# A change to a kernel

A Trainium2 kernel in raw Bass. Each change is traced through the code before it is run; then its result is given, and at the end why.

## The inputs

From the reference program:

~~~python
kernel_name = 'mk_decoder_preln_d1_seqx_r8_85ac7c'
~~~

The reference program's inputs, by name, type and shape:

~~~text
x: float32 [4, 256, 128]
ctx_1024: float32 [4, 1601, 128]
mask_Bx1xSxS2_ff0: float32 [4, 1, 256, 1601]
L0_attn_w_qkv: float32 [3072, 128]
L0_attn_w_proj: float32 [128, 1024]
L0_attn_b_proj: float32 [128]
L0_xattn_wo_w: float32 [128, 128]
L0_xattn_wo_b: float32 [128]
L0_ffn_Wgate: float32 [128, 8]
L0_ffn_bgate: float32 [8]
L0_ffn_W1: float32 [8, 128, 256]
L0_ffn_b1: float32 [8, 256]
L0_ffn_W2: float32 [8, 128, 256]
L0_ffn_b2: float32 [8, 256]
L0_ffn_Wg: float32 [8, 256, 256]
L0_ffn_bg: float32 [8, 256]
L0_ffn_Wl: float32 [8, 256, 256]
L0_ffn_bl: float32 [8, 256]
L0_ffn_W3: float32 [8, 256, 128]
L0_ffn_b3: float32 [8, 128]
~~~

## The kernel

This version passes the check below. Parts that the changes do not touch are left out, as marked.

~~~python
import concourse.bass as bass
from concourse import mybir
from contextlib import ExitStack
F32 = mybir.dt.float32
BF16 = mybir.dt.bfloat16
I16 = mybir.dt.int16
I32 = mybir.dt.int32
U32 = mybir.dt.uint32
ALU = mybir.AluOpType
ACT = mybir.ActivationFunctionType
AX = mybir.AxisListType
B, S, D = 4, 256, 128
T = B * S
NT = T // 128
S2 = 1601
KT = (S2 + 127) // 128
KFULL = S2 // 128
KTAIL = S2 - KFULL * 128
H, DH = 16, 64
HP = H // 2
XD = D // H
HG = H // 4
NE, FF = 8, 256
NG = 2 * HG
# ... lines 25 to 29 left out
OUT_TILES = ((0, S // 128), (S // 128, NT - S // 128), (NT - S // 128, NT))
LATER = (S // 128, NT)
FFN_TILES = ((0, NT - S // 128), (NT - S // 128, NT))
# ... lines 33 to 41 left out
DENSE_AT = tuple(range(5, 15))
GROUPS = B * HG
STEPS = KT * GROUPS
PAIRS = STEPS
# ... lines 46 to 48 left out
TAIL_AT = 4
UNITS = tuple(range(TAIL_AT)) + (KT - 1,) + tuple(range(TAIL_AT, KT - 1))
FINISH = (4, 7, 9)
def event_of(n):
    return 2 * (n // 3) + (n % 3 == 2)
EVENTS = event_of(2 * STEPS - 1) + 1
def halves(e):
    return (3 * (e // 2) + 2,) if e % 2 else (3 * (e // 2), 3 * (e // 2) + 1)
def pairs_at(e):
    return range(LEAD + 3 * e // 4, LEAD + 3 * (e + 1) // 4)
def maxima_with(p):
    s, i = divmod(p - KT, KT)
    return s if i == TAIL_AT and 0 <= s < GROUPS else None
def finish_at(e):
    for b in range(B - 1):
        late = e - event_of(2 * KT * HG * (b + 1) - 1)
        if late in FINISH:
            return b, FINISH.index(late)
    return None
def slot_table():
    order = []
    def pair_of_chunks(p):
        if p < PAIRS or maxima_with(p) is not None:
            order.append(("chunks", p))
    for p in range(LEAD):
        pair_of_chunks(p)
    for e in range(EVENTS):
        for p in pairs_at(e):
            pair_of_chunks(p)
        if finish_at(e):
            order.append(("finish",) + finish_at(e))
    order += [("finish", B - 1, piece) for piece in range(3)]
    table = {key: n for n, key in enumerate(order)}
    for s in range(GROUPS):
        table["maxima", s] = table["chunks", KT * (s + 1) + TAIL_AT]
    return table
SLOT = slot_table()
QUERIES_AT = (15, 17, 17)
PROJECT_AT = (2, 3, 4)
# ... lines 88 to 95 stand in the diff
    def step(self, ins):
        self.n += 1
        ins.then_inc(self.sem, 1)
        self.eng.wait_ge(self.sem, self.base + self.n)
    def later(self, ins):
        self.n += 1
        ins.then_inc(self.sem, 1)
    def join(self):
        self.eng.wait_ge(self.sem, self.base + self.n)
    def repetition(self, start, i, steps):
        self.base, self.n = start + i * steps, 0
    def after(self, start, repetitions, steps):
        assert self.n == steps, (self.n, steps)
        self.base, self.n = start + repetitions * steps, 0
def wait(eng, semaphore, value):
    if not isinstance(value, int) or value > 0:
        eng.wait_ge(semaphore, value)
def settle(eng, tally, i):
    if not isinstance(i, int):
        eng.sem_inc(tally, 1)
def batch_of(hp, b, steps):
    n = b + steps
    return (hp, n) if 0 <= n < B else (hp + 1, n - B) if n >= B else (hp - 1, n + B)
def repeat(eng, count, body):
    body(0)
    with eng.Fori(1, count - 1) as i:
        body(i)
    body(count - 1)
def decoder_layer(nc, x, ctx_in, mask, w_qkv, w_proj, b_proj, wo_w, wo_b, Wgate, bgate,
                  W1, b1, W2, b2, Wg, bg, Wl, bl, W3, b3, out):
    stack = ExitStack()
    with stack:
# ... lines 128 to 134 left out
        acc = x_in
# ... lines 136 to 141 left out
        xnT = sb("xnT", [128, T])
        stats = sb("stats", [128, NT, 6])
        meanvar = sb("meanvar", [128, NT, 2])
        var_eps = sb("var_eps", [128, NT])
        std = sb("std", [128, NT])
        rstd = sb("rstd", [128, NT])
# ... lines 148 to 154 left out
        wgate = sb("wgate", [128, NE])
# ... lines 156 to 172 left out
        gate = sb("gate", [128, NT, NE])
# ... lines 174 to 179 left out
        earlier = sb("earlier", [128, 128], BF16)
# ... lines 181 to 196 left out
        region_b = sb("region_b", [128, 2 * S2 + KT * D + KT * VCOLS + HP * S])
# ... lines 198 to 203 left out
        v_next = cut(region_b, KT * D).rearrange("p (t d) -> p t d", t=KT)
        v_aug = cut(region_b, KT * VCOLS).rearrange("p (t c) -> p t c", t=KT)
# ... lines 206 to 208 left out
        raw_0 = cut(q_words, KT * D).rearrange("p (t d) -> p t d", t=KT)
# ... lines 210 to 226 left out
        assert at <= 2 * S2 + KT * D + KT * VCOLS + HP * S
# ... lines 228 to 252 left out
        v_odd = cut(region_p, KT * (H * VW + 32 - VW)).rearrange("p (t c) -> p t c", t=KT)
        xoT = cut(region_p, HG * S).rearrange("p (g q) -> p g q", g=HG)
# ... lines 255 to 291 left out
        pair = [stack.enter_context(nc.psum_tensor(f"pair{i}", [128, 1024], F32)) for i in range(4)]
# ... lines 293 to 310 left out
        shift_loaded = sem("shift_loaded")
# ... lines 312 to 370 left out
        slot_done = sem("slot_done")
# ... lines 372 to 383 left out
        x2_made = sem("x2_made")
        gate_mm = sem("gate_mm")
# ... lines 386 to 398 left out
        copies_made = sem("copies_made")
# ... lines 400 to 419 left out
        w_rows = w_qkv.rearrange("(c h e) d -> e h c d", c=3, h=HP)
        mask_tiles = mask.rearrange("b a (t p) k -> (b a) t p k", p=128)
        CTX_ORDER = (0, 2, 3, 1)
        ctx_home = ((raw_0, raw_0[:, KFULL, :]), (raw_2, tail_2), (raw_3, tail_3), (v_next, v_next[:, KFULL, :]))
        def ctx_load(eng, b, home, signal):
            whole, tail = home
            eng.dma_start(whole[:, 0:KFULL, :],
                          ctx_in[b, 0:KFULL * 128, :].rearrange("(t p) d -> p t d", p=128)).then_inc(signal, 16)
            eng.dma_start(tail[0:KTAIL, :], ctx_in[b, KFULL * 128:S2, :]).then_inc(signal, 16)
        def half_of(h):
            return h // 2, h % 2 * 1024, (1024, S2 - 1024)[h % 2], pair[1 if h < 2 else 2]
        y_tiles = ydisp[0:2 * T, :].rearrange("(k t p) d -> k p t d", k=2, p=128)
        def half_load(eng, half):
            tiles = slice(half * NT // 2, (half + 1) * NT // 2)
            for u in range(RING_Y):
                eng.wait_ge(ydisp_written[u], 16 * len(range(u, NBLK, RING_Y)))
            for k in range(2):
                eng.dma_start(ytok[:, k, tiles, :], y_tiles[k, :, tiles, :]).then_inc(ytok_loaded[half], 16)
        def half_store(eng, half):
            tiles = slice(half * NT // 2, (half + 1) * NT // 2)
            eng.wait_ge(y_added[half], 1)
            eng.dma_start(out_tiles[:, tiles, :], acc[:, tiles, :]).then_inc(out_written, 16)
        def half_add(eng, half, signal):
            tiles = slice(half * NT // 2, (half + 1) * NT // 2)
            eng.wait_ge(ytok_loaded[half], 32)
            eng.wait_ge(acc_made, 1)
            eng.tensor_tensor(acc[:, tiles, :], acc[:, tiles, :], ytok[:, 0, tiles, :], ALU.add).then_inc(signal, 1)
            eng.wait_ge(signal, 1)
            eng.tensor_tensor(acc[:, tiles, :], acc[:, tiles, :], ytok[:, 1, tiles, :], ALU.add).then_inc(y_added[half], 1)
        up_bank = (pair[0][:, 0:512], pair[0][:, 512:1024])
        gl_bank = (pair[1][:, 0:512], pair[1][:, 512:1024])
        xT_bank, y_bank = pair[2][:, 512:640], pair[3][:, 512:640]
        bias_bank = pair[0][:, 800:800 + 8 * NE]
        rank_bank, total_bank = pair[1][:, 512:512 + NT * NE], (pair[0][:, 768:768 + NE], pair[3][:, 512:512 + NE])
        xn_later = xn[:, slice(*LATER), :].rearrange("p t (h a d) -> p (t h) a d", a=2, d=XD)
        def later_rows(p):
            return qnat_123.rearrange("p t h (a r) -> p (t h) a r", a=2)[:, :, :, 8 * p:8 * p + 8]
        @block.sync
        def _(sp):
            sp.dma_start(x_in[:, :, :], x_tiles).then_inc(x_loaded, 16)
            sp.dma_start(wnat[:, 0, :, :], w_rows[:, 0, :, :]).then_inc(wnat_loaded[0], 16)
            sp.dma_start(x1[:, :, :].rearrange("p t d -> p (t d)"), w_proj).then_inc(wproj_loaded, 16)
            ctx_load(sp, CTX_ORDER[0], ctx_home[0], ctx_loaded[0])
            for a in range(2):
                sp.dma_start(xo[:, :].rearrange("o (g a e) -> o a g e", g=HG, a=2)[:, a, :, :],
                             wo_w.rearrange("o (a g e) -> o a g e", a=2, g=HG)[:, a, :, :]).then_inc(small_loaded, 16)
            sp.dma_start(bproj_bc[:, :], b_proj.partition_broadcast(128)).then_inc(small_loaded, 16)
            sp.dma_start(wob_bc[:, :], wo_b.partition_broadcast(128)).then_inc(small_loaded, 16)
            sp.dma_start(bgate_bc[:, :], bgate.partition_broadcast(128)).then_inc(small_loaded, 16)
            sp.dma_start(wgate[:, :], Wgate).then_inc(small_loaded, 16)
            sp.dma_start(b3_sb[:, :], b3).then_inc(small_loaded, 16)
            sp.dma_start(wnat[:, 1, :, :], w_rows[:, 1, :, :]).then_inc(wnat_loaded[1], 16)
            for k in range(1, B):
                ctx_load(sp, CTX_ORDER[k], ctx_home[k], ctx_loaded[k])
                sp.dma_start(wnat[:, 2:HP, k - 1, :], w_rows[:, 2:HP, k - 1, :]).then_inc(wnat_loaded[2], 16)
            def image_store(k):
                sp.wait_ge(cast_made, 6 * (k + 1))
                for p, (i, j) in enumerate(PRODUCTS):
                    for a in range(2):
                        sp.dma_start(kimg[CTX_ORDER[k], 64 * a + 8 * p:64 * a + 8 * p + 8, :, :].rearrange("d h k -> h d k"),
                                     kparts[64 * a:64 * a + 64, k % 2, j, :]).then_inc(kimg_written[k % 2], 16)
            def ones_load(u):
                for a in range(2):
                    sp.dma_start(kstack[64 * a + SHIFT:64 * a + SROWS, u, :, :],
                                 ones.unsqueeze(1).broadcast_to([SROWS - SHIFT, HP, S2])).then_inc(ones_loaded, 16)
            for k in range(B):
# ... lines 486 to 492 left out
            def shift_load(s):
                b, g = divmod(s, HG)
                sp.wait_ge(slot_done, SLOT["maxima", s] + 1)
# ... lines 496 to 498 left out
            for s in range(GROUPS):
                shift_load(s)
            sp.wait_ge(mclamp_made, 2 * B)
            for j in range(NBLK):
                if j in (0, AHEAD):
                    part = j // AHEAD
                    sp.wait_ge(table_made, 1 + part)
                    sp.wait_ge(dispatched[part], 32 * (FFN_TILES[part][1] - FFN_TILES[part][0]))
# ... lines 507 to 515 left out
        def _(pool):
# ... lines 517 to 528 left out
            def move_values(nat, home, signal):
                for rows, tiles in ((128, slice(0, KFULL)), (KTAIL, slice(KFULL, KT))):
# ... lines 531 to 546 left out
            def pads_store(first, end):
                pool.dma_start(xdisp[first * 128:end * 128, 0:D + 1].rearrange("(n p) c -> p n c", p=128),
                               pad_row.unsqueeze(1).broadcast_to([128, end - first, D + 1])).then_inc(pads_written, 16)
# ... lines 550 to 590 left out
            def split_maxima(s):
                pool.wait_ge(nmax_made, s + 1)
                if s >= 2:
                    pool.wait_ge(slot_done, SLOT["maxima", s - 2] + 1)
# ... lines 595 to 618 left out
            for k in range(2):
                pool.iota(xrow[:, :, k, D + 1].bitcast(I32), pattern=[[128, NT]], base=k * T, channel_multiplier=1).then_inc(copies_made, 1)
            def experts_load():
                pool.wait_ge(shift_loaded, 32 * (GROUPS - 1))
                last = event_of(2 * KT * HG * (B - 1) - 1)
                pool.wait_ge(st_mm, last + 1)
                pool.wait_ge(xpv_mm, KT * HG * (B - 1))
# ... lines 626 to 632 left out
            for s in range(1, GROUPS):
                split_maxima(s)
                if s == GROUPS - 2:
                    experts_load()
                b, g = divmod(s, HG)
                if 1 <= b < B - 1 and g == 0:
                    pool.wait_ge(st_mm, event_of(2 * KT * HG * b - 1) + 1)
# ... lines 640 to 644 left out
                if b + 1 < B and g == 2:
                    if b:
                        pool.wait_ge(v_loaded, 32 * b)
                        pool.wait_ge(xpv_mm, KT * HG * b)
# ... lines 649 to 652 left out
            def dispatch(part):
                tiles = slice(*FFN_TILES[part])
                pool.wait_ge(xn_made, 4 + part)
                pool.tensor_copy(xrow[:, tiles, 1, 0:D], xrow[:, tiles, 0, 0:D]).then_inc(copies_made, 1)
                pool.wait_ge(copies_made, 3 + part)
                pool.wait_ge(slots_made, 1 + part)
                for t in range(*FFN_TILES[part]):
# ... lines 660 to 672 left out
        def _(pe):
# ... lines 674 to 679 left out
            def ctx_transposes(h):
# ... lines 681 to 684 left out
                elif h:
                    pe.wait_ge(qkv_rounded, 3 * (h - 1) + 3)
                for t in (range(0, 8), range(8, KT))[h % 2]:
# ... lines 688 to 693 left out
            def ctx_subtract(h, i):
                k, first, size, home = half_of(h)
# ... lines 696 to 698 left out
                for c in range(0, size, 512):
                    end = min(c + 512, size)
                    last = pe.matmul(home[:, c:end], negb, kparts[:, k % 2, i, first + c:first + end],
# ... lines 702 to 717 left out
            def project_qk(hp, c):
# ... lines 719 to 726 left out
                for n in range(2):
                    last = pe.matmul(qkv_home(hp, c)[:, n * 512:(n + 1) * 512], wT[:, c * 128:(c + 1) * 128],
                                     xnT[:, n * 512:(n + 1) * 512], start=True, stop=True)
                last.then_inc(qkv_mm, 1)
            def project_v(hp):
                pe.wait_ge(qkv_rounded, 3 * hp + 2 if hp else 1)
                for t in range(NT):
                    last = pe.matmul(qkv_home(hp, 2)[:, t * 128:(t + 1) * 128], xnT[:, t * 128:(t + 1) * 128],
                                     wT[:, 256:384], start=True, stop=True)
                last.then_inc(qkv_mm, 1)
            def dots(hp, b):
# ... lines 738 to 741 left out
                for h in range(2):
                    rows = slice(64 * h, 64 * h + 64)
# ... lines 744 to 789 left out
            def head_pair(hp):
                first, last = hp == 0, hp == HP - 1
                half = hp + 2 if hp + 2 < 2 * B else None
                for b in range(B):
# ... lines 794 to 800 left out
                    if half is not None and b == 2:
                        ctx_transposes(half)
                    if half is not None and b == 3:
                        ctx_subtract(half, 0)
                    if b < 2 and not last:
                        project_qk(hp + 1, b)
                    if (b or not first) and (b != 2 or last):
                        attn_values(*batch_of(hp, b, -1))
                    if half is not None and b == 3:
                        ctx_subtract(half, 1)
# ... lines 811 to 848 left out
            def chunks(p, masked):
                n, s, c, home = SLOT["chunks", p], p // KT, UNITS[p % KT], pair[SLOT["chunks", p] % 2]
                b, g = divmod(s, HG)
# ... lines 852 to 856 left out
                wait(pe, slot_done, n - 1)
# ... lines 858 to 866 left out
                if c < KT - 1:
# ... lines 868 to 879 left out
            def pair_of_chunks(p, masked):
                if p < PAIRS:
                    chunks(p, masked)
                elif maxima_with(p) is not None:
                    wait(pe, slot_done, SLOT["chunks", p] - 1)
                    maxima_T(maxima_with(p), pair[SLOT["chunks", p] % 2]).then_inc(slot_full, 1)
            def tile_scores(e, masked):
                wait(pe, expt_made, e - 1)
                for n in halves(e):
                    s, t = divmod(n // 2, KT)
# ... lines 890 to 893 left out
                for j in range(2):
                    for n in halves(e):
                        (s, t), a = divmod(n // 2, KT), n % 2
                        b, g = divmod(s, HG)
                        rows = 128 if t < KFULL else KTAIL
                        keys = slice(t * 128, t * 128 + rows)
# ... lines 900 to 909 left out
            def tile_values(m):
                s, t = divmod(m, KT)
                b, g = divmod(s, HG)
# ... lines 913 to 917 left out
                pe.wait_ge(expt_made, event_of(2 * m + 1) + 1)
                for j in range(2):
                    for a in range(2):
                        n, h = 2 * m + a, 2 * a + j
                        c, k = VW * (HP * a + 2 * g + j), n % 3 * CHUNK + j * S
                        last = pe.matmul(pair[3][32 * h:32 * h + 32, 512 + s % 2 * S:512 + (s % 2 + 1) * S],
                                         v_heads[b % 2][0:rows, t, c:c + 32], pT[0:rows, n // 3 % 2, k:k + S],
                                         start=(t == 0), stop=(t == KT - 1))
                last.then_inc(xpv_mm, 1)
            def finish_tiles(b, piece, home):
                n = SLOT["finish", b, piece]
                wait(pe, slot_done, n - 1)
                if piece == 0:
                    pe.wait_ge(xoT_made, HG * (b + 1))
                    for t in range(2):
                        for g in range(HG):
# ... lines 934 to 936 left out
                elif piece == 1:
                    pe.wait_ge(slot_done, SLOT["finish", b, 0] + 1)
                    for t in range(2):
                        last = pe.transpose(home[:, t * 128:(t + 1) * 128], cnat[:, t, :], ident[:, :])
                    last.then_inc(slot_full, 1)
                else:
                    pe.wait_ge(slot_done, SLOT["finish", b, 1] + 1)
                    for t in range(2):
                        last = pe.matmul(home[:, t * 128:(t + 1) * 128], cT[:, t * 128:(t + 1) * 128], woT[:, :],
                                         start=True, stop=True)
                    last.then_inc(slot_full, 1)
            def cross_attention(masked):
                for p in range(LEAD):
                    if p in PROJECT_AT:
                        t = 5 + PROJECT_AT.index(p)
                        project_out(1 if t < OUT_TILES[1][1] else 2, (t, t + 1))
                    pair_of_chunks(p, masked)
                    if p in DENSE_AT:
                        dense(pair[3][:, 512:1024])
                    for b in range(1, B):
                        if QUERIES_AT[b - 1] == p:
                            queries_T(b, pair[2 + (b + 1) % 2])
                pe.wait_ge(qstack_made, B)
                tile_scores(0, masked)
                for e in range(EVENTS + 1):
                    if e + 1 < EVENTS:
                        tile_scores(e + 1, masked)
                    for m in range(STEPS):
                        if event_of(2 * m + 1) == e - 1:
                            tile_values(m)
                    if e < EVENTS:
                        for p in pairs_at(e):
                            pair_of_chunks(p, masked)
                        if finish_at(e):
# ... lines 971 to 977 stand in the diff
                    if e == RANK_AT:
                        ranks(0)
                        totals(0)
            def gates(part):
                pe.wait_ge(xnT_made, 2 + part)
                for t in range(*FFN_TILES[part]):
                    last = pe.matmul(pair[1][:, t * NE:(t + 1) * NE], xnT[:, t * 128:(t + 1) * 128], wgate[:, :],
                                     start=True, stop=True)
                last.then_inc(gate_mm, 1)
            def ranks(part):
                first, end = FFN_TILES[part]
                pe.wait_ge(consts_made, 1)
                pe.wait_ge(member_made, 1 + part)
                bank = rank_bank.rearrange("p (t e) -> p t e", t=NT)
                pe.matmul(bank[:, first:end, :], earlier[:, :], member[:, first:end, :], start=True, stop=True)
                for i in range(end - 1):
                    then = max(first, i + 1)
                    last = pe.matmul(bank[:, then:end, :], all_ones[:, :],
                                     member[:, i, :].unsqueeze(1).broadcast_to([128, end - then, NE]),
                                     start=False, stop=True, skip_group_check=True)
                last.then_inc(rank_mm, 1)
            def totals(part):
                bank, end = total_bank[part], FFN_TILES[part][1]
                for t in range(end):
                    last = pe.matmul(bank, all_ones[:, :], member[:, t, :], start=(t == 0), stop=(t == end - 1))
                last.then_inc(total_mm, 1)
            def biases_T():
                pe.wait_ge(experts_loaded, 16 * 9)
                for f in range(2):
                    last = pe.transpose(bias_bank[:, f * 4 * NE:(f + 1) * 4 * NE], bias_nat[0:4 * NE, f * 128:(f + 1) * 128],
                                        ident[0:4 * NE, 0:4 * NE])
                last.then_inc(bias_rows_T, 1)
            def last_finish():
                finish_tiles(B - 1, 0, pair[2])
                finish_tiles(B - 1, 1, pair[3][:, 0:256])
                biases_T()
                finish_tiles(B - 1, 2, pair[3][:, 256:512])
            pe.wait_ge(flag_made, 1)
            flag = pe.value_load(mask_flag[0:1, :].bitcast(U32))
            with pe.If(flag == 0):
# ... lines 1018 to 1022 left out
            xn_transposes(5, pair[2], FFN_TILES[1])
# ... lines 1024 to 1092 left out
        def _(act):
            def ctx_cast(h, i):
                k, first, size, home = half_of(h)
# ... lines 1096 to 1101 left out
                act.activation(kparts[:, k % 2, i, first:first + size], home[:, 0:size], ACT.Copy).then_inc(cast_made, 1)
            def std_of(n, tiles=(0, NT)):
                act.wait_ge(var_made, n)
                act.activation(std[:, slice(*tiles)], var_eps[:, slice(*tiles)], ACT.Sqrt).then_inc(std_made, 1)
# ... lines 1106 to 1139 left out
            xn_move(1, xnT[:, :], pair[2][:, :])
# ... lines 1141 to 1153 left out
            def head_pair(hp):
                first, last = hp == 0, hp == HP - 1
                half = hp + 2 if hp + 2 < 2 * B else None
                for b in range(B):
# ... lines 1158 to 1160 left out
                    if b or not first:
                        attn_move(*batch_of(hp, b, -1))
                    if half is not None and b == 3:
                        ctx_cast(half, 1)
# ... lines 1165 to 1170 left out
                    if half is not None and b >= 2:
                        ctx_cast(half, 0 if b == 2 else 2)
# ... lines 1173 to 1194 left out
            for t in range(*LATER):
                last = act.activation(xn[:, t, :].rearrange("p (h a d) -> p a h d", a=2, d=XD),
                                      x1[:, t, :].rearrange("p (a h d) -> p a h d", a=2, d=XD),
                                      ACT.Identity, scale=rstd[:, t:t + 1], bias=nbias[:, t:t + 1])
# ... lines 1199 to 1214 left out
            def tile_exp(e):
                first, last = halves(e)[0], halves(e)[-1]
                rows = 128 if first // 2 % KT < KFULL or last // 2 % KT < KFULL else KTAIL
                k, size = first % 3 * CHUNK, CHUNK * (last + 1 - first)
# ... lines 1219 to 1221 left out
                act.activation(pT[0:rows, first // 3 % 2, k:k + size], home[0:rows, 0:size], ACT.Exp).then_inc(expt_made, 1)
            def group_move(s):
                act.wait_ge(xpv_mm, KT * (s + 1))
                if s >= HG:
                    act.wait_ge(slot_full, SLOT["finish", s // HG - 1, 0] + 1)
                act.activation(xoT[:, s % HG, :], pair[3][:, 512 + s % 2 * S:512 + (s % 2 + 1) * S], ACT.Copy).then_inc(xoT_made, 1)
            def weights_exp(part):
                tiles = slice(*FFN_TILES[part])
                act.wait_ge(gdiff_made, 1 + part)
                act.activation(gw[:, tiles, 1], gw[:, tiles, 0], ACT.Exp).then_inc(gexp_made, 1)
            for e in range(EVENTS):
                tile_exp(e)
                for s in range(GROUPS - 1):
                    if e == event_of(2 * KT * (s + 1) - 1) + 1:
                        group_move(s)
                if e == WEIGHTS_AT:
                    weights_exp(0)
                if e == XNT_AT + 2:
                    xn_move(2, xnT[:, 0:128 * FFN_TILES[0][1]], pair[0][:, 0:128 * FFN_TILES[0][1]])
            group_move(GROUPS - 1)
# ... lines 1242 to 1244 left out
            std_of(4, FFN_TILES[1])
            xn_move(3, xnT[:, 128 * FFN_TILES[1][0]:T], pair[2][:, 0:T - 128 * FFN_TILES[1][0]])
# ... lines 1247 to 1261 left out
                               scale=xblk[:, j % RING_X, D:D + 1]).then_inc(yblk_made, 1)
            def stage_up(j):
                if j in (0, AHEAD):
                    act.wait_ge(table_made, 1 + j // AHEAD)
                expert[j] = act.value_load(table[0:1, 1, j:j + 1], min_val=0, max_val=NE - 1)
                wait(act, up_mm, j - 1)
                act.activation(staged[:, j % 2, 0:2 * FF], w12[:, bass.ds(expert[j] * (2 * FF), 2 * FF)],
                               ACT.Copy).then_inc(wup_staged, 1)
            def stage_gl(j):
                wait(act, gl_mm, j - 1)
                act.activation(staged[:, j % 2, 2 * FF:6 * FF], wgl[:, bass.ds(expert[j] * (4 * FF), 4 * FF)],
                               ACT.Copy).then_inc(wgl_staged, 1)
            act.wait_ge(experts_loaded, 16 * 9)
            expert = [None] * NBLK
            stage_up(0)
            block_move(0)
            stage_gl(0)
            for j in range(NBLK + 2):
                if j + 1 < NBLK:
                    block_move(j + 1)
                    stage_up(j + 1)
                if j >= 2:
                    y_move(j - 2)
                if 1 <= j <= NBLK:
                    gate_silu(j - 1)
                if j + 1 < NBLK:
                    stage_gl(j + 1)
            act.wait_ge(comb_T, 1)
            act.activation(combT[:, :, :].rearrange("e t p -> e (t p)"), pair[0][0:NE, :], ACT.Copy).then_inc(combT_made, 1)
            half_load(act, 1)
            half_store(act, 1)
# ... lines 1293 to 1299 stand in the diff
                chain.step(dve.tensor_scalar(root.bitcast(I32), var_eps[:, cut_].bitcast(I32), 1, None, ALU.logical_shift_right))
# ... lines 1301 to 1310 stand in the diff
                chain.step(last)
            def norm_var(tiles):
                for t in range(*tiles):
                    last = dve.bn_aggr(meanvar[:, t, :], stats[:, t, :])
                chain.step(last)
                cut_ = slice(*tiles)
                return dve.tensor_scalar(var_eps[:, cut_], meanvar[:, cut_, 1], LN_EPS, None, ALU.add)
            def norm_apply(n, src, tiles):
                for t in range(*tiles):
                    out_, in_ = xn[:, t, :] if n < 4 else xrow[:, t, 0, 0:D], src[:, t, :]
                    if n == 2:
                        out_, in_ = out_.rearrange("p (h a d) -> p a h d", a=2, d=XD), in_.rearrange("p (a h d) -> p a h d", a=2, d=XD)
                    last = dve.tensor_scalar(out_, in_, meanvar[:, t, 0:1], rstd[:, t:t + 1], ALU.subtract, ALU.mult)
                last.then_inc(xn_made, 1)
            def norm_inverse(root, tiles):
                dve.wait_ge(std_made, root)
                return dve.reciprocal(rstd[:, slice(*tiles)], std[:, slice(*tiles)])
            def layer_norm(n, root, src, tiles=(0, NT), meanwhile=None):
                norm_stats(src, tiles)
                norm_var(tiles).then_inc(var_made, 1)
                if meanwhile:
                    meanwhile()
                chain.step(norm_inverse(root, tiles))
                norm_apply(n, src, tiles)
            def truncate(out_, floor16):
                return dve.scalar_tensor_tensor(out_, floor16, 0.0, floor16, ALU.is_lt, ALU.add)
            dve.wait_ge(x_loaded, 16)
            layer_norm(1, 1, x_in)
            dve.wait_ge(small_loaded, 16 * 7)
            chain.step(dve.tensor_scalar(bproj_fx[:, :], bproj_bc[:, :], FXP * NUDGE, -0.5, ALU.mult, ALU.add))
            def make_qkv(hp, c):
# ... lines 1342 to 1372 left out
            def mask_probe(u, slot, half):
                dve.wait_ge(probe_loaded[slot], 16 * (u + 1) if slot else 16)
                keys = slice(0, S2 // 2) if half == 0 else slice(S2 // 2, S2)
                home = mask_hi[:, bass.ds(2 * u + half, 1)] if slot and not isinstance(u, int) else mask_hi[:, 2 * u + half:2 * u + half + 1]
# ... lines 1377 to 1381 left out
            def head_pair(hp):
                chain.repetition(start, hp, steps)
                first, last = (isinstance(hp, int) and hp == end for end in (0, HP - 1))
                for b in range(B):
# ... lines 1386 to 1394 left out
                    if b or not first:
# ... lines 1396 to 1401 left out
                    if b == 0 and not first:
                        make_qkv(hp, 2)
                    if b >= 2 and not first and not last:
# ... lines 1405 to 1407 left out
                    if b == 2 and last:
                        for half in range(2):
                            mask_probe(HP - 2, 1, half)
            repeat(dve, HP, head_pair)
            chain.after(start, HP, steps)
            def out_floor(c):
                first, end = OUT_TILES[c]
                floor16 = qkv16[:, 0, 128 * first:128 * end].rearrange("p (t d) -> p t d", t=end - first)
                dve.wait_ge(proj_mm, c + 1)
                dve.scalar_tensor_tensor(floor16, out_home[c].rearrange("p (t d) -> p t d", t=end - first), NUDGE,
                                         bproj_fx[:, :].unsqueeze(1).broadcast_to([128, end - first, D]),
                                         ALU.mult, ALU.add).then_inc(out_moved, 1)
            def out_add(tiles, number):
                first, end = tiles
                cut_ = slice(first, end)
                floor16 = qkv16[:, 0, 128 * first:128 * end].rearrange("p (t d) -> p t d", t=end - first)
                chain.step(truncate(xn[:, cut_, :], floor16))
                dve.scalar_tensor_tensor(x1[:, cut_, :], xn[:, cut_, :], 1.0 / FXP, x_in[:, cut_, :], ALU.mult,
                                         ALU.add).then_inc(x1_made, 1)
                dve.wait_ge(x1_made, number)
            def out_first():
                tiles = slice(*OUT_TILES[0])
# ... lines 1430 to 1447 left out
            def out_later(p):
                if p == OUT_AT:
# ... lines 1450 to 1453 left out
                    norm_stats(x1, LATER)
                if p == VAR_AT:
                    norm_var(LATER).then_inc(var_made, 1)
                if p == ROOT_AT:
                    chain.step(norm_inverse(3, LATER))
                    dve.scalar_tensor_tensor(nbias[:, slice(*LATER)], meanvar[:, slice(*LATER), 0], -1.0, rstd[:, slice(*LATER)],
                                             ALU.mult, ALU.mult).then_inc(rstd_made, 1)
            out_first()
            def chunk_maxima(p):
                n, s, c = SLOT["chunks", p], p // KT, UNITS[p % KT]
# ... lines 1464 to 1468 left out
                if c < KT - 1:
# ... lines 1470 to 1475 left out
                last.then_inc(slot_done, 1)
                if p % KT == KT - 1:
                    dve.wait_ge(slot_done, n + 1)
                    wait(dve, nparts_made, s - 1)
                    dve.tensor_reduce(nmax[:, s % 2, :], smax[:, s % 2, :, :], AX.X, ALU.max, negate=True).then_inc(nmax_made, 1)
            def maxima_move(s, home):
                wait(dve, shift_loaded, 32 * (s - 1))
                return dve.tensor_copy(nmT[:, s % 2, :], maxima_in(home))
            def pair_of_chunks(p):
                if p < PAIRS:
                    chunk_maxima(p)
                elif maxima_with(p) is not None:
                    dve.wait_ge(slot_full, SLOT["chunks", p] + 1)
                    maxima_move(maxima_with(p), pair[SLOT["chunks", p] % 2]).then_inc(slot_done, 1)
            def finish_tiles(b, piece, home):
                n = SLOT["finish", b, piece]
                if piece == 0:
                    dve.wait_ge(slot_full, n + 1)
                    heads = home[:, :].rearrange("p (t h c) -> p t h c", t=2, h=H)
                    chain.step(dve.reciprocal(rsum_x[:, :, :], heads[:, :, :, XD]))
                    dve.tensor_tensor(cnat.rearrange("p t (h c) -> p t h c", h=H), heads[:, :, :, 0:XD],
                                      rsum_x[:, :, :].unsqueeze(3).broadcast_to([128, 2, H, XD]), ALU.mult).then_inc(slot_done, 1)
                elif piece == 1:
                    dve.wait_ge(slot_full, n + 1)
                    dve.tensor_copy(cT, home[:, 0:S]).then_inc(slot_done, 1)
                else:
                    dve.wait_ge(slot_full, n + 1)
                    wait(dve, x2_made, b)
                    dve.tensor_tensor(xo2, home[:, 0:S].rearrange("p (t d) -> p t d", t=2),
                                      wob_bc[:, :].unsqueeze(1).broadcast_to([128, 2, D]), ALU.add).then_inc(slot_done, 1)
                    dve.wait_ge(slot_done, n + 1)
                    dve.scalar_tensor_tensor(acc[:, 2 * b:2 * b + 2, :], xo2, 0.0, x1[:, 2 * b:2 * b + 2, :], ALU.max,
                                             ALU.add).then_inc(x2_made, 1)
            def route(part):
                first, end = FFN_TILES[part]
                tiles, count = slice(first, end), end - first
                every = [128, count, NE]
                dve.wait_ge(gate_mm, 1 + part)
                chain.step(dve.tensor_tensor(gate[:, tiles, :], pair[1][:, first * NE:end * NE].rearrange("p (t e) -> p t e", t=count),
                                             bgate_bc[:, :].unsqueeze(1).broadcast_to(every), ALU.add))
                for t in range(first, end):
                    last = dve.max(gtop[:, t, :], gate[:, t, :])
                chain.step(last)
                dve.tensor_tensor(gw[:, tiles, 0], gtop[:, tiles, 1], gtop[:, tiles, 0], ALU.subtract).then_inc(gdiff_made, 1)
                for t in range(first, end):
                    last = dve.max_index(gidx[:, t, :], gtop[:, t, :], gate[:, t, :])
                chain.step(last)
                chain.step(dve.tensor_copy(gidf[:, tiles, :], gidx[:, tiles, :]))
                dve.wait_ge(iota_made, 1)
                for k in range(2):
                    last = dve.tensor_tensor(pick[:, k, tiles, :], iota_e[:, :].unsqueeze(1).broadcast_to(every),
                                             gidf[:, tiles, k:k + 1].broadcast_to(every), ALU.is_equal)
                chain.step(last)
                dve.tensor_tensor(member[:, tiles, :], pick[:, 0, tiles, :], pick[:, 1, tiles, :], ALU.add).then_inc(member_made, 1)
                dve.wait_ge(gexp_made, 1 + part)
                chain.step(dve.tensor_scalar(gw[:, tiles, 2], gw[:, tiles, 1], 1.0, None, ALU.add))
                chain.step(dve.reciprocal(xrow[:, tiles, 0, D], gw[:, tiles, 2]))
                chain.step(dve.tensor_tensor(xrow[:, tiles, 1, D], gw[:, tiles, 1], xrow[:, tiles, 0, D], ALU.mult))
                dve.wait_ge(consts_made, 7)
                dve.wait_ge(rank_mm, 1 + part)
                chain.step(dve.tensor_tensor(place[:, tiles, :], rank_bank.rearrange("p (t e) -> p t e", t=NT)[:, tiles, :],
                                             home_e[:, :].unsqueeze(1).broadcast_to(every), ALU.add))
                for k in range(2):
                    last = dve.tensor_tensor(slot_at[:, k, tiles, :], pick[:, k, tiles, :], place[:, tiles, :], ALU.mult)
                chain.step(last)
                for k in range(2):
                    last = dve.tensor_reduce(slotf[:, k, tiles], slot_at[:, k, tiles, :], AX.X, ALU.add)
                chain.step(last)
                dve.tensor_copy(slots[:, :, tiles], slotf[:, :, tiles]).then_inc(slots_made, 1)
                for k in range(2):
                    last = dve.tensor_tensor(pickw[:, k, tiles, :], pick[:, k, tiles, :],
                                             xrow[:, tiles, k, D:D + 1].broadcast_to(every), ALU.mult)
# ... lines 1548 to 1550 left out
            def block_table(first, end, leap):
                count = end - first
                every = [128, count, NE]
                rows, experts = tablef[:, 0, first:end], tablef[:, 1, first:end]
                past_ = past[:, 0:count, :]
                chain.step(dve.tensor_tensor(past_, iota_j[:, 0:count].unsqueeze(2).broadcast_to(every),
# ... lines 1557 to 1561 left out
                chain.step(dve.tensor_tensor(rows, rows, iota_row[:, 0:count], ALU.add))
                if first:
                    chain.step(dve.tensor_scalar(rows, rows, ahead[:, 0:1], None, ALU.add))
                dve.tensor_copy(table[:, :, first:end], tablef[:, :, first:end]).then_inc(table_made, 1)
            def blocks_in(part):
                square = [128, NE, NE]
                dve.wait_ge(total_mm, 1 + part)
                chain.step(dve.tensor_tensor(over, total_bank[part].unsqueeze(2).broadcast_to(square),
                                             (whole_128, steps_128)[part][:, :].unsqueeze(1).broadcast_to(square),
                                             (ALU.is_ge, ALU.is_gt)[part]))
                chain.step(dve.tensor_reduce(nblocks, over, AX.X, ALU.add))
                chain.step(dve.tensor_tensor(over, nblocks.unsqueeze(1).broadcast_to(square), upto[:, :, :], ALU.mult))
                dve.tensor_scalar(leaps, nblocks, -128.0, float(T), ALU.mult, ALU.add)
                chain.step(dve.tensor_reduce(ends, over, AX.X, ALU.add))
            def blocks_ahead():
                blocks_in(0)
                block_table(0, AHEAD, leaps)
                dve.wait_ge(table_made, 1)
                chain.step(dve.tensor_tensor(nblocks, ends, nblocks, ALU.subtract))
                dve.tensor_scalar(nblocks, nblocks, float(AHEAD), 128.0, ALU.min, ALU.mult)
                chain.step(dve.tensor_scalar(ends, ends, float(AHEAD), None, ALU.min))
                dve.tensor_copy(taken[:, :], ends)
                chain.step(dve.scalar_tensor_tensor(ahead[:, :], ends, 128.0, nblocks, ALU.mult, ALU.subtract))
                chain.step(dve.memset(leap_ahead[:, :], 0.0))
                chain.step(dve.tensor_copy(leap_ahead[:, 0:NE - 1], ahead[:, 1:NE]))
            def blocks_behind():
                blocks_in(1)
                dve.tensor_tensor(leaps, leaps, leap_ahead[:, :], ALU.add)
                chain.step(dve.tensor_tensor(ends, ends, taken[:, :], ALU.subtract))
                block_table(AHEAD, NBLK, leaps)
            for p in range(LEAD):
                out_later(p)
                pair_of_chunks(p)
            for e in range(EVENTS):
                for p in pairs_at(e):
                    pair_of_chunks(p)
# ... lines 1598 to 1610 stand in the diff
            finish_tiles(B - 1, 1, pair[3][:, 0:256])
            finish_tiles(B - 1, 2, pair[3][:, 256:512])
            dve.wait_ge(x2_made, B)
            layer_norm(5, 4, acc, FFN_TILES[1])
            route(1)
            dve.wait_ge(biasT_made, 1)
            expert = [None] * NBLK
            def zed_of(j):
                if j in (0, AHEAD):
                    dve.wait_ge(table_made, 1 + j // AHEAD)
                expert[j] = dve.value_load(table[0:1, 1, j:j + 1], min_val=0, max_val=NE - 1)
                dve.wait_ge(up_mm, j + 1)
                wait(dve, gl_mm, j - 1)
                chain.step(dve.tensor_tensor(upb.rearrange("p (m t) -> p m t", m=4), up_bank[j % 2].rearrange("p (m t) -> p m t", m=4),
                                             bias_T[:, bass.ds(expert[j] * 8, 4)].unsqueeze(2).broadcast_to([128, 4, 128]), ALU.add))
                dve.tensor_tensor(zed[:, j % 2, :], upb[:, 0:FF], upb[:, FF:2 * FF], ALU.mult).then_inc(z_made, 1)
            def gl_bias(j):
                dve.wait_ge(gl_mm, j + 1)
                dve.tensor_tensor(glb[:, j % 2, :].rearrange("p (m t) -> p m t", m=4), gl_bank[j % 2].rearrange("p (m t) -> p m t", m=4),
                                  bias_T[:, bass.ds(expert[j] * 8 + 4, 4)].unsqueeze(2).broadcast_to([128, 4, 128]),
                                  ALU.add).then_inc(glb_made, 1)
            def ogl_of(j):
                dve.wait_ge(silu_made, j + 1)
                wait(dve, y_mm, j - 1)
                dve.tensor_tensor(ogl[:, j % 2, :], silu[:, j % 2, :], glb[:, j % 2, FF:2 * FF], ALU.mult).then_inc(ogl_made, 1)
            for j in range(NBLK + 1):
                if j < NBLK:
                    zed_of(j)
                if j >= 1:
                    gl_bias(j - 1)
# ... lines 1641 to 1644 left out
            dve.tensor_tensor(acc[:, :, :], acc[:, :, :], pair[1][:, :].rearrange("p (t d) -> p t d", t=NT),
# ... lines 1646 to 1665 left out
~~~

## The check

Each version is built for the chip and then run in the instruction-level simulator with its race detector on. The run must end, and the outputs must be finite and agree with the reference within bounds. A version can fail by a data race, a semaphore race, a deadlock, NaN or inf, wrong values, a read of memory that it has not written, or a refusal by the build. The simulator fills memory that was never written with NaN and refuses most reads of bytes that still belong to an earlier tile.

## Change 1, to the kernel above

~~~diff
--- before.py
+++ after.py
@@ -88,8 +88,9 @@
 OUT_AT, VAR_AT, ROOT_AT = 4, 6, 7
 MAXIMA_AT = 4 * REST // 2 * 2 + 60
 assert MAXIMA_AT + 64 <= CHUNK
-X2_AT = event_of(2 * (KT * (GROUPS - 2) + KT - 2)) - 2
-XNT_AT, GATE_AT, WEIGHTS_AT, RANK_AT = X2_AT + 5, X2_AT + 9, X2_AT + 12, X2_AT + 14
+NORM_AT = tuple(event_of(2 * KT * HG * (B - 1) - 1) + late for late in (14, 17, 20, 23, 26))
+ROUTE_AT = next(e for e in range(EVENTS) if PAIRS + TAIL_AT in pairs_at(e))
+XNT_AT, GATE_AT, WEIGHTS_AT, RANK_AT = ROUTE_AT - 4, ROUTE_AT, ROUTE_AT + 3, ROUTE_AT + 4
 class Chain:
     def __init__(self, eng, sem):
         self.eng, self.sem, self.base, self.n = eng, sem, 0, 0
@@ -971,7 +972,7 @@
                             b, piece = finish_at(e)
                             finish_tiles(b, piece, pair[SLOT["finish", b, piece] % 2])
                     if e == XNT_AT:
-                        pe.wait_ge(slot_done, SLOT["maxima", GROUPS - 1] + 1)
+                        pe.wait_ge(slot_done, SLOT["chunks", PAIRS - 1] + 1)
                         xn_transposes(4, pair[0], FFN_TILES[0])
                     if e == GATE_AT:
                         gates(0)
@@ -1293,7 +1294,7 @@
         @block.vector
         def _(dve):
             chain = Chain(dve, dve_step)
-            def norm_root(tiles):
+            def norm_guess(tiles):
                 cut_ = slice(*tiles)
                 root, half, square = rstd[:, cut_], std[:, cut_], meanvar[:, cut_, 1]
                 chain.step(dve.tensor_scalar(half, var_eps[:, cut_], -0.5, None, ALU.mult))
@@ -1301,10 +1302,26 @@
                 chain.step(dve.tensor_copy(square, root.bitcast(I32)))
                 chain.step(dve.tensor_scalar(square, square, -1.0, ROOT_MAGIC, ALU.mult, ALU.add))
                 chain.step(dve.tensor_copy(root.bitcast(I32), square))
+            def norm_newton(tiles):
+                cut_ = slice(*tiles)
+                root, half, square = rstd[:, cut_], std[:, cut_], meanvar[:, cut_, 1]
                 for _ in range(3):
                     chain.step(dve.tensor_tensor(square, root, root, ALU.mult))
                     chain.step(dve.tensor_tensor(square, square, half, ALU.mult))
                     chain.step(dve.scalar_tensor_tensor(root, square, 1.5, root, ALU.add, ALU.mult))
+            def norm_early(piece):
+                if piece == 0:
+                    dve.wait_ge(x2_made, B - 1)
+                    norm_stats(acc, FFN_TILES[0])
+                elif piece == 1:
+                    chain.step(norm_var(FFN_TILES[0]))
+                elif piece == 2:
+                    norm_guess(FFN_TILES[0])
+                elif piece == 3:
+                    norm_newton(FFN_TILES[0])
+                else:
+                    dve.wait_ge(copies_made, 2)
+                    norm_apply(4, acc, FFN_TILES[0])
             def norm_stats(src, tiles):
                 for t in range(*tiles):
                     last = dve.bn_stats(stats[:, t, :], src[:, t, :])
@@ -1598,13 +1615,9 @@
                 if finish_at(e):
                     b, piece = finish_at(e)
                     finish_tiles(b, piece, pair[SLOT["finish", b, piece] % 2])
-                if e == X2_AT:
-                    dve.wait_ge(x2_made, B - 1)
-                    dve.wait_ge(copies_made, 2)
-                    norm_stats(acc, FFN_TILES[0])
-                    chain.step(norm_var(FFN_TILES[0]))
-                    norm_root(FFN_TILES[0])
-                    norm_apply(4, acc, FFN_TILES[0])
+                if e in NORM_AT:
+                    norm_early(NORM_AT.index(e))
+                if e == ROUTE_AT:
                     route(0)
                     blocks_ahead()
             finish_tiles(B - 1, 0, pair[2])
~~~

### Trace

1. The diff, hunk by hunk.
 - Constants: `X2_AT` goes. `NORM_AT` has five events, `ROUTE_AT` is the event of pair `PAIRS + TAIL_AT`, and `XNT_AT, GATE_AT, WEIGHTS_AT, RANK_AT` become `ROUTE_AT` plus -4, 0, 3, 4.
 - PE at `XNT_AT`: the `slot_done` wait moves from `SLOT["maxima", GROUPS - 1] + 1` to `SLOT["chunks", PAIRS - 1] + 1`, before `xn_transposes` into `pair[0]`.
 - DVE: `norm_root` is split into `norm_guess` and `norm_newton` (`rstd`, `std`, `meanvar`, chain semaphore). `norm_early` runs five pieces over `acc`, `stats`, `var_eps`, `xrow`.
 - DVE event loop: the single block at `X2_AT` becomes pieces at `NORM_AT`, with `route(0)` and `blocks_ahead()` at `ROUTE_AT`.

2. Constants. KT = 13, GROUPS = 16, STEPS = PAIRS = 208, EVENTS = event_of(415) + 1 = 277. event_of(311) = 2*103 + 1 = 207, so `NORM_AT` = 221, 224, 227, 230, 233. The pair of `ROUTE_AT` is 212, and `maxima_with(212)` gives divmod(199, 13) = (15, 4), the last maxima. LEAD is left out. The highest pair issued by event e is LEAD + 3(e+1)//4 - 1; four events advance it by exactly 3. At `XNT_AT` the highest is therefore 209, and chunk pair 207 has been issued by PE and DVE. Pairs 208 to 211 do nothing in either engine.

3. Slots. Pairs 0 to 207 take 208 slots. The finishes of b = 0, 1, 2 take nine more; the last comes at 207 + 9 = 216. `route` must follow the finish of b = 2; the old code put its maxima wait at event 260 (X2_AT = 257 - 2, plus 5). With pair 207 the last chunk, SLOT["chunks", 207] = 207 + 9 = 216, home `pair[0]`. SLOT["chunks", 212] = 217, home `pair[1]`. The finishes of b = 3 take 218 to 220 and use `pair[2]` and `pair[3]`.

4. Norm pieces. Does `x2_made >= 3` at event 221 precede its producer? Piece 2 of batch 2 runs on the same DVE queue at event 216, and its own PE feed does not wait for the norm. The wait `dve.wait_ge(x2_made, B - 1)` orders reads of `acc[:, 0:6]`. `norm_var` is wrapped in `chain.step`, the guess ends with `chain.step(dve.tensor_copy(root.bitcast(I32), square))`, and each Newton line is a step. So values pass between pieces with completion waits. The arithmetic is the old one, split.

5. Can something overwrite `stats`, `meanvar`, `std` or `rstd` between pieces? Between events 221 and 233 DVE runs chunk maxima, writing `smax` and `nmax`; no batch finish lands there. ACT's `std_of(4, FFN_TILES[1])` touches columns 6:8, after its event loop. The earlier reader of `rstd`, the ACT normalisation over `LATER`, feeds the queries that PE awaits through `qstack_made` before the event loop. These close.

6. `norm_apply(4, ...)` at 233 writes `xrow[:, 0:6, 0, 0:D]` after `copies_made >= 2`, both iotas. Those iotas stand before the pool's `split_maxima` loop, so the wait does not depend on the norm. Whether `xrow` shares bytes with another buffer is in left-out lines.

7. Deadlock at the new points? PE at `XNT_AT` awaits `slot_done >= 217`; DVE reaches chunk 207 by the same event or earlier, and PE has filled it. ACT's `xn_move(2)` is at ROUTE_AT - 2, before PE's `gates(0)` awaits `xnT_made >= 2`. DVE's `route(0)` awaits `gate_mm` from PE at ROUTE_AT. ACT supplies the exponentials at +3, PE the ranks at +4 after `member_made`, which DVE signals before it awaits `gexp_made`. `tile_scores` needs only ACT's progress and the shift rows, and the last maxima move precedes `route` on DVE. No cycle appears in printed lines.

8. `pair[0]` under the weaker wait. Slot 216 was the last chunk in `pair[0]`, and `slot_done >= 217` says DVE has finished reading it. Pair 212 uses `pair[1]`, so nothing fills `pair[0]` again before ACT moves it. `totals(0)` writes `pair[0][:, 768:776]` at +4, after `gates` has awaited ACT's move. This place closes.

9. `pair[1]` under the weaker wait. The removed wait for 218 also covered the DVE read of slot 217. Who covers it now? PE at event ROUTE_AT executes, in this order:
 - `wait(pe, slot_done, SLOT["chunks", p] - 1)`, value 216;
 - `maxima_T(maxima_with(p), pair[SLOT["chunks", p] % 2]).then_inc(slot_full, 1)`, into `pair[1]`;
 - `if e == GATE_AT:` then `gates(0)`, whose only wait is `pe.wait_ge(xnT_made, 2 + part)`, value 2.
 ACT signalled that at ROUTE_AT - 2, from transposes made before the maxima existed. Then six matmuls write `pair[1][:, 0:48]` on 128 partitions.

10. The reader: DVE at ROUTE_AT awaits `slot_full >= 218`, then `maxima_move(15, pair[1])` copies `maxima_in(home)` and signals `slot_done` 218. That wait follows the same PE instruction after which `gates` issues. Nothing makes PE await 218 before the gate matmuls. Could `tile_scores` of group 15 supply it through `shift_loaded`? Group 15 begins at half 390, event 260. In event ROUTE_AT the call `tile_scores(e + 1, masked)` comes before pair 212, so such a wait there would deadlock rather than order anything between transpose and gates. The accesses are unordered.

11. Same bank? `MAXIMA_AT + 64 <= CHUNK` and the offset 4 * REST // 2 * 2 + 60 put the maxima behind four tail blocks within one 512-column bank. 64 fp32 words would hold 128 two-byte queries, and S = 256 queries would then take one block in each bank of the home, bank 0 included. The exact view `maxima_in` is left out, so this part is an inference. `gates` writes columns 0:48 of bank 0. The Trainium skill's page on PSUM says a TensorE write and a VectorE read of one bank and quadrant collide even at disjoint columns, and that semaphores must guard by bank. If the maxima lay only in bank 1, the gate write would be clear of them.

12. Ranks write bank 1 of `pair[1]` at +4. They await `member_made`, which comes after `maxima_move` in DVE with completion waits between, so that place closes.

13. Weighing: the norm split, semaphore counts and `pair[0]` hold. The exposed access is `gates(0)` into `pair[1]` bank 0 right behind the last maxima transpose, with DVE's read of the maxima unguarded since the wait for 218 went. It would show as a PSUM bank conflict on nearly every schedule, subject to the unseen `maxima_in`. The forecast is a data race.

Verdict before the run: it fails with a data race (chance of passing: 30 in 100).

### Result

The version failed with a data race.

~~~text
PsumBankConflict: PSUM bank conflict (core 0): DVE READ(pair1) and the earlier PE WRITE(pair1) both use PSUM bank 2, partitions 0-31, and nothing orders them: the earlier instruction is PE instruction #2976 and engine DVE is only synchronized with PE instructions through #2970.
Prior Instruction I-5024 :  PE Matmult out=[dt.float32@pair1_set+40:[[1024, 128], [1, 8]]] in=[dt.float32@wgate_set:[[8, 128], [1, 8]], dt.float32@xnT_set+640:[[1024, 128], [1, 128]]] start_tensor_calc=True stop_tensor_calc=True tile_size=(128, 128) tile_position=(0, 0)  update:S[gate_mm]++1
Current Instruction I-14156 : DVE TensorCopy wait:S[shift_loaded]>=448 out=[dt.bfloat16@nmT_set+128:[[256, 24], [1, 128]]] in=[dt.bfloat16@pair1_set+640:[[2048, 24], [1, 128]]]  update:S[slot_done]++1
Prior Instruction Traceback:
  File 
~~~

## Trying a fix

Steps 9 and 10 found this. `gates(0)`, here its t = 5 matmul at `pair1` +40, is unordered with the `maxima_move` read behind `shift_loaded` >= 448. The bf16 offset 640 is fp32 column 320, in the gates' bank. PE must await `slot_done` 218 before `gates(0)`. The traceback is cut.

~~~diff
--- before.py
+++ after.py
@@ -976,4 +976,5 @@
                         xn_transposes(4, pair[0], FFN_TILES[0])
                     if e == GATE_AT:
+                        pe.wait_ge(slot_done, SLOT["maxima", GROUPS - 1] + 1)
                         gates(0)
                     if e == RANK_AT:
~~~

The gate matmuls now follow DVE's completed read of slot 217. PE has already issued that transpose, and DVE copies it before `route(0)` awaits `gate_mm`, so the new wait should close no cycle. The `pair[0]` transposes keep their earlier place, and the ranks follow `member_made`. The remaining risk is a second fault in left-out lines, such as storage shared with `xrow` or `xnT`, both now written earlier. Passing is likely. Chance of passing: 85 in 100.

The patched version passed the check.

The run confirms that the wait closes the conflict and no cycle; the patched version was not run on a chip. It cures the fault and adds only that wait, giving up any overlap of `gates(0)` with the last maxima copy. "PE must await `slot_done` 218" is too strong: a gate bank apart from the copy would also do. The forecast's storage risk guessed at left-out lines; no fault showed.

## Why change 1 failed

The deciding rule is the Trainium skill's PSUM page: a TensorE write and a VectorE read of one bank and quadrant collide when they happen at the same time, even at disjoint columns, raising `PSUM_COLLISION`, and colliding reads mostly return wrong data. Before the change, PE's wait at `XNT_AT` for `SLOT["maxima", GROUPS - 1] + 1` stood before the transposes and so before the gates; it protected both. Harm on a chip is likely where the two overlap; not run.

The trace in hindsight. The forecast was right, with the right cause. Steps 9 and 10 decided it.

Step 11 is false in "take one block in each bank of the home": the message shows one read of 24 partitions by 128 elements, fp32 words 320 to 383, in the first bank only, and its `nmT` stride of 256 fits two groups of 128. The conclusion that this bank is shared holds, though it rested on the left-out `maxima_in`. The patched version keeps the gates in that bank and orders them.

That the last maxima take slot 217, and so `pair[1]`, rests on the left-out LEAD; the message agrees, since it names `pair1`. Step 13's "nearly every schedule" was not run.

To carry over. When a semaphore wait before a PSUM write is weakened or moved, list every later PSUM write it also protected, and check each one's bank and quadrant against accesses at any columns there that VectorE or ScalarE may still have pending. Order the two, or put them in different banks or quadrants.
